# A change to a kernel

A Trainium2 kernel in raw Bass. Each change is traced through the code before it is run; then its result is given, and at the end why.

## The kernel

This version passes the check below. Parts that the changes do not touch are left out, as marked.

~~~python
from contextlib import ExitStack
import numpy as np
import concourse.bass as bass
from concourse import mybir
P = 128
OWN = P - 1
D = 256
H = 4
C = D // H
KD = D // P
BATCH = 16
ROWS = 32
VALS = D + H
BIG = float(2.0 ** 100)
LEAKY = 0.2
NORM_EPS = 1e-12
LN_EPS = 1e-5
SUM_EPS = 1e-16
NODE_AHEAD = 5
F32 = mybir.dt.float32
BF16 = mybir.dt.bfloat16
I32 = mybir.dt.int32
ALU = mybir.AluOpType
ACT = mybir.ActivationFunctionType
class Shapes:
    def __init__(self, nodes, edges, attrs):
        self.nodes, self.edges, self.attrs = nodes, edges, attrs
        self.tiles = -(-edges // OWN)
        self.blocks = -(-nodes // P)
        self.rows = self.blocks * P
        self.cols = self.tiles * OWN + 1
        self.ka = -(-attrs // 32) * 16
        self.front, self.behind = self.rows - 2, self.rows - 1
        assert nodes <= self.rows - 2 and BATCH % 2 == 0 and BATCH < ROWS
class Lane:
    def __init__(self, sem):
        self.sem, self.count, self.program, self.seen = sem, 0, [], {}
    def _add(self, build, after, sem, step):
        waits = []
        for mark in after:
            if mark is not None and self.seen.get(id(mark[0]), 0) < mark[1]:
                self.seen[id(mark[0])] = mark[1]
                waits.append(mark)
        self.program.append((waits, build, sem, step))
    def do(self, build, after=()):
        self._add(build, after, self.sem, 1)
        self.count += 1
        return self.sem, self.count
    def dma(self, build, slot, after=()):
        self._add(build, after, slot.sem, 16)
        slot.count += 16
        return slot.sem, slot.count
    def hold(self, after):
        self._add(None, after, None, 0)
    def play(self, eng):
        for waits, build, sem, step in self.program:
            for s, value in waits:
                eng.wait_ge(s, value)
            if build is not None:
                build(eng).then_inc(sem, step)
class Slot:
    def __init__(self, sem):
        self.sem, self.count = sem, 0
class Phase:
    def __init__(self, nc, name):
        self.nc, self.name, self.stack = nc, name, ExitStack()
    def __enter__(self):
        self.stack.__enter__()
        self.pe, self.dve, self.act, self.pool, self.sp = (
            Lane(self.sem(n)) for n in ("pe", "dve", "act", "pool", "sp"))
        return self
    def sb(self, name, shape, dtype=F32):
        return self.stack.enter_context(self.nc.sbuf_tensor(f"{self.name}_{name}", shape, dtype))
    def psum(self, name):
        return self.stack.enter_context(self.nc.psum_tensor(f"{self.name}_{name}", [P, 512], F32))
    def sem(self, name):
        return self.stack.enter_context(self.nc.semaphore(f"{self.name}_{name}_done"))
    def slots(self, name, n):
        return [Slot(self.sem(f"{name}{i}")) for i in range(n)]
    def __exit__(self, kind, *rest):
        if kind is None:
            with self.nc.Block() as block:
                for start, lane in ((block.tensor, self.pe), (block.vector, self.dve), (block.scalar, self.act),
                                    (block.gpsimd, self.pool), (block.sync, self.sp)):
                    start(lane.play)
        return self.stack.__exit__(kind, *rest)
def rows_of(table, index):
    return dict(in_=table, in_offset=bass.IndirectOffsetOnAxis(ap=index, axis=0))
def constants(nc, keep, t, s):
    k = {}
    def sb(name, shape, dtype=F32):
        k[name] = keep.enter_context(nc.sbuf_tensor(name, shape, dtype))
        return k[name]
    ident = sb("ident", [P, P])
# ... lines 95 to 106 left out
        pe, dve, pool, sp = ph.pe, ph.dve, ph.pool, ph.sp
        load = ph.slots("load", 5)
        got_src = sp.dma(lambda e: e.dma_start(src[:], t["src_cols"]), load[0])
        got_dst = sp.dma(lambda e: e.dma_start(dst[:], t["dst_cols"]), load[0])
        got_w = sp.dma(lambda e: e.dma_start(weight[:], t["weight_cols"]), load[0])
# ... lines 112 to 135 left out
        ends = [ph.sb(f"ends{i}", [P, P]) for i in range(2)]
# ... lines 137 to 139 left out
        copied = [None, None]
# ... lines 141 to 171 left out
def single_rows(nc, keep, t, s):
    batches = -(-s.tiles // BATCH)
    singles = keep.enter_context(nc.sbuf_tensor("singles", [1, batches, H * ROWS + 1], F32))
    with Phase(nc, "single") as ph:
        dve, sp = ph.dve, ph.sp
        ends = ph.sb("ends", [1, 2, s.tiles], I32)
        endf = ph.sb("endf", [1, 2, s.tiles])
        pen = ph.sb("pen", [1, s.tiles])
        load = ph.slots("load", 1)[0]
        sp.dma(lambda e: e.dma_start(ends[:, 0, :], t["dst_cols"][0:1, :]), load)
        m = sp.dma(lambda e: e.dma_start(ends[:, 1, :], t["dst_cols"][P - 1:P, :]), load)
        z = dve.do(lambda e: e.memset(singles[:], -BIG))
        m = dve.do(lambda e: e.tensor_copy(endf[:], ends[:]), [m])
        m = dve.do(lambda e: e.tensor_tensor(pen[:], endf[:, 0, :], endf[:, 1, :], ALU.not_equal), [m])
        m = dve.do(lambda e: e.tensor_scalar(pen[:], pen[:], -BIG, None, ALU.mult), [m])
        for j in range(batches):
            n = min(BATCH, s.tiles - j * BATCH)
            for h in range(H):
                dve.do(lambda e, j=j, n=n, h=h: e.tensor_copy(
                    singles[:, j, ROWS * h + 1:ROWS * h + 1 + n], pen[:, j * BATCH:j * BATCH + n]), [m, z])
    return singles
class RunSums:
    GROUP = 4
    PAIRS = 3
    RING = 2 * PAIRS
    def __init__(self, ph, k, s, width, table):
        self.ph, self.k, self.s, self.width, self.table = ph, k, s, width, table
        self.mask = ph.sb("run_mask", [P, self.RING, P])
        self.link = ph.sb("link_mask", [P, self.PAIRS, P])
        self.vals = ph.sb("vals", [P, self.RING, width])
        self.out = [[ph.psum(f"sum{u}{half}") for half in range(2)] for u in range(2)]
        self.rows = ph.sb("sum_rows", [P, 2, self.GROUP, width])
        self.stores = ph.slots("store", 2)
        self.summed = {}
        self.used = {}
        self.evac, self.stored = {}, {}
        self.view = table.rearrange("(t p) c -> p t c", p=P)
    def free(self, i):
        return self.used.get(i // 2 - self.PAIRS)
    def make_masks(self, i):
# ... lines 212 to 218 left out
        return dve.do(lambda e: e.tensor_scalar(
            self.link[:, i // 2 % self.PAIRS, :], k["slot_of"][:], k["link_end"][:, i:i + 1], None, ALU.is_le))
    def carry(self, p, after, scale=None):
        act, dve, v = self.ph.act, self.ph.dve, self.vals
        w, u = self.width, 2 * p % self.RING
# ... lines 224 to 231 left out
        return dve.do(lambda e: e.tensor_tensor(v[0:1, u, D:w], v[0:1, u, D:w], scale, ALU.mult), [m])
    def sum_first(self, p, after):
        i, out, w, u = 2 * p + 1, self.out[p % 2][1], self.width, (2 * p + 1) % self.RING
        if i < self.s.tiles:
            self.ph.pe.do(lambda e: e.matmul(
                out[:, 0:w], self.mask[:, u, :], self.vals[:, u, :], start=True, stop=False),
                after + [self.evac.get(i - 4)])
    def sum_rest(self, p, after):
        pe, w, u = self.ph.pe, self.width, 2 * p % self.RING
        first, second = self.out[p % 2]
        if 2 * p + 1 < self.s.tiles:
            self.summed[2 * p + 1] = pe.do(lambda e: e.matmul(
                second[:, 0:w], self.link[:, p % self.PAIRS, :], self.vals[:, u, :], start=False, stop=True), after)
        self.summed[2 * p] = self.used[p] = pe.do(lambda e: e.matmul(
            first[:, 0:w], self.mask[:, u, :], self.vals[:, u, :], start=True, stop=True),
            after + [self.evac.get(2 * p - 4)])
    def keep(self, p):
        if p < 0:
            return
        ph, w, grp, end = self.ph, self.width, self.GROUP, min(2 * p + 2, self.s.tiles)
        g = 2 * p // grp
        for i in range(end - 1, 2 * p - 1, -1):
            out = self.out[p % 2][i % 2]
            self.evac[i] = ph.act.do(lambda e, i=i, out=out: e.activation(
                self.rows[:, g % 2, i % grp, :], out[:, 0:w], ACT.Copy), [self.summed[i], self.stored.get(g - 2)])
        if end % grp == 0 or end == self.s.tiles:
            self.stored[g] = ph.sp.dma(lambda e: e.dma_start(
                self.view[:, g * grp:end, :], self.rows[:, g % 2, 0:end - g * grp, :]),
                self.stores[g % 2], [self.evac[2 * p]])
    def finish(self):
        self.ph.sp.hold([(x.sem, x.count) for x in self.stores])
def edge_pass_weighted(nc, k, t, s, table):
    with Phase(nc, "e0") as ph:
        pe, dve, act, pool, sp = ph.pe, ph.dve, ph.act, ph.pool, ph.sp
        AHEAD = 6
        x = ph.sb("x", [P, AHEAD, D])
        got = ph.slots("x", AHEAD)
        sums = RunSums(ph, k, s, D, table)
        ident = k["ident"]
        load = ph.slots("load", 1)[0]
        num = ph.sb("num", [P, s.tiles], I32)
        part = ph.sb("part", [P, s.tiles], I32)
        hi = ph.sb("hi", [P, s.tiles])
        lo = ph.sb("lo", [P, s.tiles])
# ... lines 276 to 278 left out
        count = ph.psum("count")
# ... lines 280 to 288 left out
        R = sums.RING
        for i in range(s.tiles + 4):
# ... lines 291 to 297 left out
                           [m_lo, m_io, counted.get(i - 4)])
                hot[i] = dve.do(lambda e, i=i: e.tensor_scalar(one_hi[:, i % 4, :], iota[:, 0:s.blocks], hi[:, i:i + 1],
                                                               None, ALU.is_equal), [m_hi, counted.get(i - 4)])
            p = (i - 3) // 2
            if i >= 3 and i % 2 == 1 and 2 * p < s.tiles:
                if p:
                    carried[p] = sums.carry(p, [weighted[2 * p]])
# ... lines 305 to 315 left out
                        count[0:s.blocks, 0:P], one_hi[:, n % 4, :], one_lo[:, n % 4, :],
                        start=(n == 0), stop=(n == s.tiles - 1)), [hot[n]])
                sums.keep(p - 1)
        sums.keep((s.tiles - 1) // 2)
        sums.finish()
        B = s.blocks
        cnt = ph.sb("cnt", [B, P])
        run = ph.sb("run", [B, P])
        before = ph.sb("before", [B, B])
# ... lines 325 to 339 left out
        m_has = pe.do(lambda e: e.transpose(small[:, 256:256 + B], has[:], ident[0:B, 0:B]), [m_has])
        dve.do(lambda e: e.tensor_copy(k["last_row"][:], small[:, 128:128 + B]), [m_has])
        dve.do(lambda e: e.tensor_copy(k["has_edge"][:], small[:, 256:256 + B]), [m_has])
def edge_pass_attention(nc, name, k, t, s, w_edge, kv_rows, q_rows, singles, table):
    CH = 8
    RUNS_READY = 8
    STEPS = 9
    LAG = BATCH + STEPS
    NV, NG, NE = LAG + 4, 12, 3
    ident = k["ident"]
    batches = -(-s.tiles // BATCH)
    T = s.tiles
    with Phase(nc, name) as ph:
        pe, dve, act, pool, sp = ph.pe, ph.dve, ph.act, ph.pool, ph.sp
        sums = RunSums(ph, k, s, VALS, table)
        we = ph.sb("we", [s.ka, 2, D])
        ea = ph.sb("ea", [s.ka, NE, 2, CH * OWN + 1])
        kv = ph.sb("kv", [P, NG, 2, D])
# ... lines 358 to 361 left out
        ex = ph.sb("ex", [P, 2, H, ROWS])
        pe_e = [ph.psum("e0"), ph.psum("e1")]
        back, small = ph.psum("back"), ph.psum("small")
        flat = small[:, 2 * H * ROWS:2 * H * ROWS + P]
        d_int = ph.sb("d_int", [P, 2, P], I32)
        d_f = ph.sb("d_f", [P, P])
        pen = ph.sb("pen", [P, 2, P + 1])
# ... lines 369 to 371 left out
        ends = ph.sb("ends", [P, 2])
        RW = H * ROWS
# ... lines 374 to 381 left out
        got_w = sp.dma(lambda e: e.dma_start(we[:], w_edge), w_slot)
# ... lines 383 to 391 left out
        st = {}
        pen_read, lr_read, ex_read = {}, {}, {}
        def load_attrs(c):
            n = min(CH, T - c * CH) * OWN + 1
            ea_mark[c] = sp.dma(lambda e: e.dma_start(
                ea[:, c % NE, :, 0:n], t["attr_cols"][:, :, c * CH * OWN:c * CH * OWN + n]),
                got_ea[c % NE], [ea_read.get(c - NE)])
        def gather(i):
            u = i % NG
            pool.dma(lambda e: e.indirect_dma_start(
                out=kv[:, u, :, :].rearrange("p a d -> p (a d)"), out_offset=None,
                **rows_of(kv_rows, k["src_sb"][:, i:i + 1])), got_rows[u], [v_written.get(i - NG), dots.get(i - NG)])
            gathered[i] = pool.dma(lambda e: e.indirect_dma_start(
                out=q[:, u, :], out_offset=None, **rows_of(q_rows, k["dst_sb"][:, i:i + 1])), got_rows[u])
        edge_done, gathered = {}, {}
        def edge_product(i):
            c, off = i // CH, (i % CH) * OWN
            for a in range(2):
                m = pe.do(lambda e, a=a: e.matmul(
                    pe_e[i % 2][:, 0:D], ea[:, c % NE, a, off:off + P], we[:, a, :], start=(a == 0), stop=(a == 1)),
                    [ea_mark[c], got_w, v_written.get(i - 2), kj_read.get(i - 2)])
            ea_read[c] = edge_done[i] = m
        def logits(i):
            m, j, r = edge_done[i], i // BATCH, i % BATCH + 1
            mk = kj_read[i] = dve.do(lambda e: e.tensor_tensor(
                kj[:, i % 2, :], kv[:, i % NG, 0, :], pe_e[i % 2][:, 0:D], ALU.add), [gathered[i], m, dots.get(i - 2)])
            v_written[i] = dve.do(lambda e: e.tensor_tensor(
                vj[:, i % NV, :], kv[:, i % NG, 1, :], pe_e[i % 2][:, 0:D], ALU.add), [v_read.get(i - NV)])
            for h in range(H):
                hs = slice(h * C, h * C + C)
                m = dve.do(lambda e, h=h, hs=hs: e.tensor_tensor_reduce(
                    kj[:, i % 2, hs], kj[:, i % 2, hs], q[:, i % NG, hs], 1.0, 0.0, ALU.mult, ALU.add,
                    logit[:, j % 2, h, r:r + 1]), [mk, z0, turned.get(j - 2)])
            dots[i] = m
# ... lines 426 to 439 left out
        st["dz"] = dve.do(lambda e: e.memset(d_int[:], 0))
        def forward(out, data, j, initial, after):
            return dve.do(lambda e: e.tensor_tensor_scan(
                out[:], pen[:, j % 2, 0:P], data, initial, ALU.add, ALU.max), after)
        def backward(out, data, j, initial, after):
            return dve.do(lambda e: e.tensor_tensor_scan(
                out[:, ::-1], pen[:, j % 2, 1:P + 1][:, ::-1], data[:, ::-1], initial, ALU.add, ALU.max), after)
        def setup_step(j, step):
# ... lines 448 to 473 left out
                st["outs"] = dve.do(lambda e: e.tensor_tensor_scan(
                    out_b[:, 1:2 + RW][:, ::-1], singles[:, j, :][:, ::-1], row_b[:, 1:2 + RW][:, ::-1], -BIG,
                    ALU.add, ALU.max), [*both, z4])
                st["fs"] = both[-1]
            elif step == 4:
                m = pe.do(lambda e: e.transpose(back[:, P:P + 1], out_f[0:1, 0:RW], ident[0:1, 0:1]),
                          [st["outs"], st["fs"], st.get("ends"), st.get("exc")])
                st["across"] = pe.do(lambda e: e.transpose(back[:, P + 1:P + 2], out_b[0:1, 2:2 + RW], ident[0:1, 0:1]), [m])
            elif step == 5:
                st["ends"] = dve.do(lambda e: e.tensor_copy(ends[:], back[:, P:P + 2]), [st["across"], st.get("mx")])
# ... lines 484 to 489 left out
                m = pe.do(lambda e: e.transpose(small[0:1, 0:RW], mx[:, 0:1], ident[:]), [st["mx"], *[st["outs"]]])
                st["edge_rows"] = pe.do(lambda e: e.transpose(small[0:1, RW:2 * RW], mx[:, P - 1:P], ident[:]), [m])
            elif step == 7:
                m = pe.do(lambda e: e.transpose(back[:, 0:P], lrj, ident[:]), [st["exp"], st.get("exc"), st["ends"]])
                lr_read[j] = m
                st["exc"] = ex_ready[j] = act.do(lambda e: e.activation(
                    ex[:, j % 2, :, :].rearrange("p h r -> p (h r)"), back[:, 0:P], ACT.Copy), [m, ex_read.get(j - 2)])
# ... lines 497 to 525 left out
        def sum_rest(p):
            sums.sum_rest(p, rest[p])
            sums.keep(p - 1)
# ... lines 529 to 535 left out
        AHEAD = NG - 3
# ... lines 537 to 539 left out
        for i in range(T + LAG + 4):
            if i < T:
# ... lines 542 to 548 left out
                    gather(i + AHEAD)
                if i + 1 < T:
                    edge_product(i + 1)
                logits(i)
            for j, step in todo.get(i, ()):
                setup_step(j, step)
            if 0 <= i - LAG < T:
                weigh(i - LAG)
# ... lines 557 to 560 left out
                sum_rest((n - 3) // 2)
        sums.keep((T - 1) // 2)
        sums.finish()
class NodeTools:
    def __init__(self, ph, k):
        self.ph, self.k = ph, k
        self.stats = ph.sb("stats", [P, 2, 6])
        self.mv = ph.sb("mv", [P, 2, 2])
        self.rs = ph.sb("rs", [P, 2])
        self.eps = ph.sb("eps", [P, 1])
        self.eps_ok = ph.dve.do(lambda e: e.memset(self.eps[:], LN_EPS))
        self.read = {}
    def spread(self, b, x, after):
        dve, act, u = self.ph.dve, self.ph.act, b % 2
        m = dve.do(lambda e: e.bn_stats(self.stats[:, u, :], x), [*after, self.read.get(b - 2)])
        m = dve.do(lambda e: e.bn_aggr(self.mv[:, u, :], self.stats[:, u, :]), [m])
        return act.do(lambda e: e.activation(self.rs[:, u:u + 1], self.mv[:, u, 1:2], ACT.Sqrt, bias=self.eps[:, 0:1]),
                      [m, self.eps_ok])
    def normalize(self, b, out, x, after):
        dve, u = self.ph.dve, b % 2
        m = dve.do(lambda e: e.reciprocal(self.rs[:, u:u + 1], self.rs[:, u:u + 1]), after)
        self.read[b] = dve.do(lambda e: e.tensor_scalar(
            out, x, self.mv[:, u, 0:1], self.rs[:, u:u + 1], ALU.subtract, ALU.mult), [m])
        return self.read[b]
class Turn:
    def __init__(self, ph, k, name):
        self.ph, self.k = ph, k
        self.psum = ph.psum(f"{name}_turn")
        self.cols = ph.sb(f"{name}_cols", [P, 2, KD, P])
        self.copied, self.used = {}, {}
    def __call__(self, b, x, after):
        ph, u = self.ph, b % 2
        for a in range(KD):
            m = ph.pe.do(lambda e, a=a: e.transpose(
                self.psum[:, a * P:(a + 1) * P], x[:, a * P:(a + 1) * P], self.k["ident"][:]),
                [*after, self.copied.get(b - 1)])
        self.copied[b] = ph.act.do(lambda e: e.activation(
            self.cols[:, u, :, :].rearrange("p a n -> p (a n)"), self.psum[:, 0:KD * P], ACT.Copy),
            [m, self.used.get(b - 2)])
        return self.copied[b]
class Project:
    def __init__(self, ph, k, s, t, conv, turn, tables):
        self.ph, self.turn, self.tables = ph, turn, tables
        self.w = ph.sb("w_proj", [P, KD, 4 * D])
        self.bias = ph.sb("b_proj", [P, 4 * D])
        self.psum = [ph.psum("proj0"), ph.psum("proj1")]
        self.rows = ph.sb("proj_rows", [P, 2, 4 * D])
        self.stores = ph.slots("proj", 2)
        load = ph.slots("proj_w", 1)[0]
        ph.sp.dma(lambda e: e.dma_start(self.w[:], t[f"w_proj{conv}"]), load)
        self.got = ph.sp.dma(lambda e: e.dma_start(self.bias[:], t[f"b_proj{conv}"].to_broadcast([P, 4 * D])), load)
        self.done, self.added, self.stored = {}, {}, {}
    def products(self, b, cols_ready):
        ph, u = self.ph, b % 2
        for half in range(2):
            cs = slice(half * 2 * D, (half + 1) * 2 * D)
            for a in range(KD):
                m = ph.pe.do(lambda e, a=a, cs=cs, half=half: e.matmul(
                    self.psum[half][:, 0:2 * D], self.turn.cols[:, u, a, :], self.w[:, a, cs],
                    start=(a == 0), stop=(a == KD - 1)), [cols_ready, self.got, self.added.get((b - 1, half))])
            self.done[b, half] = self.turn.used[b] = m
    def biased(self, b, half):
        ph, u, cs = self.ph, b % 2, slice(half * 2 * D, (half + 1) * 2 * D)
        kv, qs = self.tables
        m = self.added[b, half] = ph.dve.do(lambda e: e.tensor_tensor(
            self.rows[:, u, cs], self.psum[half][:, 0:2 * D], self.bias[:, cs], ALU.add),
            [self.done[b, half], self.stored.get(b - 2)])
        r = slice(b * P, (b + 1) * P)
        if half == 0:
            ph.sp.dma(lambda e: e.dma_start(kv[r, :], self.rows[:, u, 0:2 * D]), self.stores[u], [m])
        else:
            ph.sp.dma(lambda e: e.dma_start(qs[0][r, :], self.rows[:, u, 2 * D:3 * D]), self.stores[u], [m])
            self.stored[b] = ph.sp.dma(lambda e: e.dma_start(qs[1][r, :], self.rows[:, u, 3 * D:4 * D]), self.stores[u])
    def finish(self):
        self.ph.sp.hold([(x.sem, x.count) for x in self.stores])
def gather_sums(ph, k, s, width, table):
    buf = ph.sb("agg", [P, NODE_AHEAD, width])
    slots = ph.slots("agg", NODE_AHEAD)
    marks, read = {}, {}
    def fetch(b):
        if b < s.blocks:
            marks[b] = ph.pool.dma(lambda e: e.indirect_dma_start(
                out=buf[:, b % NODE_AHEAD, :], out_offset=None, **rows_of(table, k["last_row"][:, b:b + 1])),
                slots[b % NODE_AHEAD], [read.get(b - NODE_AHEAD)])
    return buf, marks, read, fetch
def node_pass_resnorm(nc, k, t, s, sums_table, x1_table, tables):
    with Phase(nc, "n0") as ph:
        pe, dve, act, sp = ph.pe, ph.dve, ph.act, ph.sp
        tools = NodeTools(ph, k)
        agg, agg_got, agg_read, fetch = gather_sums(ph, k, s, D, sums_table)
        w12 = ph.sb("w12", [P, 2, KD, D])
        bias = ph.sb("bias", [P, 2, D])
        x = ph.sb("x", [P, NODE_AHEAD, D])
        xt = ph.sb("xt", [P, NODE_AHEAD, KD, P])
        y = ph.sb("y", [P, 2, D])
        nb = ph.sb("nb", [P, 2, D])
        o = ph.sb("o", [P, 2, D])
        o2 = ph.sb("o2", [P, 2, D])
        x1 = ph.sb("x1", [P, 3, D])
        ss = ph.sb("ss", [P, 2])
        lin = [ph.psum("lin0"), ph.psum("lin1")]
        turn_y, turn_x = Turn(ph, k, "y"), Turn(ph, k, "x")
        project = Project(ph, k, s, t, 1, turn_x, tables)
        load_w = ph.slots("w", 1)[0]
        sp.dma(lambda e: e.dma_start(w12[:, 0, :, :], t["w1"]), load_w)
        sp.dma(lambda e: e.dma_start(w12[:, 1, :, :], t["w2"]), load_w)
        sp.dma(lambda e: e.dma_start(bias[:, 0, :], t["b1"].to_broadcast([P, D])), load_w)
        m_w = sp.dma(lambda e: e.dma_start(bias[:, 1, :], t["b2"].to_broadcast([P, D])), load_w)
        m_bias = dve.do(lambda e: e.tensor_tensor(bias[:, 0, :], bias[:, 0, :], bias[:, 1, :], ALU.add), [m_w])
        got_x, stores = ph.slots("x", NODE_AHEAD), ph.slots("x1", 3)
        x_mark, x_read, lin_read, lin_done, x1_done, x1_stored, o_read = {}, {}, {}, {}, {}, {}, {}
        def load(b):
            if b < s.blocks:
                u = b % NODE_AHEAD
                sp.dma(lambda e: e.dma_start(x[:, u, :], t["x_rows"][b * P:(b + 1) * P, :]), got_x[u],
                       [x_read.get(b - NODE_AHEAD), lin_done.get(b - NODE_AHEAD)])
                x_mark[b] = sp.dma(lambda e: e.dma_start(xt[:, u, :, :], t["x_cols"][:, :, b * P:(b + 1) * P]), got_x[u])
                fetch(b)
        y_done, o_done, roots = {}, {}, {}
        def neighbours(b):
            u = b % 2
            m = agg_read[b] = dve.do(lambda e: e.tensor_scalar(
                nb[:, u, :], agg[:, b % NODE_AHEAD, :], k["has_edge"][:, b:b + 1], None, ALU.mult), [agg_got[b]])
            m = dve.do(lambda e: e.tensor_tensor(y[:, u, :], nb[:, u, :], x[:, b % NODE_AHEAD, :], ALU.mult),
                       [m, x_mark[b], turn_y.copied.get(b - 2)])
            y_done[b] = dve.do(lambda e: e.tensor_tensor(y[:, u, :], y[:, u, :], nb[:, u, :], ALU.add), [m])
        def linear_own(b):
            u = b % 2
            for a in range(KD):
                pe.do(lambda e, a=a: e.matmul(lin[u][:, 0:D], xt[:, b % NODE_AHEAD, a, :], w12[:, 0, a, :], start=(a == 0), stop=False),
                      [x_mark[b], m_w, lin_read.get(b - 2)])
        def linear_neighbours(b, cols):
            u = b % 2
            for a in range(KD):
                m = pe.do(lambda e, a=a: e.matmul(lin[u][:, 0:D], turn_y.cols[:, u, a, :], w12[:, 1, a, :],
                                                  start=False, stop=(a == KD - 1)), [cols])
            lin_done[b] = turn_y.used[b] = m
        def leaky(b):
            u = b % 2
            m = lin_read[b] = dve.do(lambda e: e.tensor_tensor(o[:, u, :], lin[u][:, 0:D], bias[:, 0, :], ALU.add),
                                     [lin_done[b], m_bias, o_read.get(b - 2)])
            o_done[b] = dve.do(lambda e: e.scalar_tensor_tensor(
                o2[:, u, :], o[:, u, :], LEAKY, o[:, u, :], ALU.mult, ALU.max), [m])
        def norm(b):
            u = b % 2
            q = act.do(lambda e: e.activation(o[:, u, :], o2[:, u, :], ACT.Square, accum_out=ss[:, u:u + 1]), [o_done[b]])
            roots[b] = act.do(lambda e: e.activation(ss[:, u:u + 1], ss[:, u:u + 1], ACT.Sqrt), [q])
        def residual(b):
            u = b % 2
            q = dve.do(lambda e: e.tensor_scalar(ss[:, u:u + 1], ss[:, u:u + 1], NORM_EPS, None, ALU.max), [roots[b]])
            q = dve.do(lambda e: e.reciprocal(ss[:, u:u + 1], ss[:, u:u + 1]), [q])
            m = x_read[b] = dve.do(lambda e: e.scalar_tensor_tensor(
                o[:, u, :], o2[:, u, :], ss[:, u:u + 1], x[:, b % NODE_AHEAD, :], ALU.mult, ALU.add), [q])
            roots[b] = tools.spread(b, o[:, u, :], [m])
        def normalized(b):
            u, v = b % 2, b % 3
            m = x1_done[b] = o_read[b] = tools.normalize(
                b, x1[:, v, :], o[:, u, :], [roots[b], x1_stored.get(b - 3), turn_x.copied.get(b - 3)])
            x1_stored[b] = sp.dma(lambda e: e.dma_start(x1_table[b * P:(b + 1) * P, :], x1[:, v, :]), stores[v], [m])
        B = s.blocks
# ... lines 721 to 723 left out
        for b in range(B + 2):
# ... lines 725 to 727 left out
                cols_x = turn_x(b - 2, x1[:, (b - 2) % 3, :], [x1_done[b - 2]])
            if b < B:
                cols_y = turn_y(b, y[:, b % 2, :], [y_done[b]])
                linear_own(b)
            if 0 <= b - 1 < B:
                norm(b - 1)
            if b + 1 < B:
                neighbours(b + 1)
            if b >= 2:
                project.products(b - 2, cols_x)
            if b < B:
                linear_neighbours(b, cols_y)
            if 0 <= b - 1 < B:
                residual(b - 1)
            if b >= 2:
# ... lines 743 to 749 left out
        sp.hold([(x.sem, x.count) for x in stores])
def conv_rows(ph, k, s, sums_table, skip_table):
    agg, agg_got, agg_read, fetch = gather_sums(ph, k, s, VALS, sums_table)
    skip = ph.sb("skip", [P, NODE_AHEAD, D])
    got = ph.slots("skip", NODE_AHEAD)
    rec = ph.sb("rec", [P, 2, H])
    rows = ph.sb("rows", [P, 2, D])
    marks, read, used = {}, {}, {}
    def load(b):
        if b < s.blocks:
            fetch(b)
            marks[b] = ph.sp.dma(lambda e: e.dma_start(skip[:, b % NODE_AHEAD, :], skip_table[b * P:(b + 1) * P, :]),
                                 got[b % NODE_AHEAD], [read.get(b - NODE_AHEAD)])
# ... lines 763 to 772 left out
    return load, rows, rows_ready, used
def node_pass_hidden(nc, k, t, s, sums_table, skip_table, tables):
    with Phase(nc, "n1") as ph:
        load, rows, rows_ready, used = conv_rows(ph, k, s, sums_table, skip_table)
        turn = Turn(ph, k, "h")
        project = Project(ph, k, s, t, 2, turn, tables)
        done = {}
        def hidden(b):
            m = rows_ready(b)
            done[b] = ph.dve.do(lambda e: e.tensor_scalar(
                rows[:, b % 2, :], rows[:, b % 2, :], 0.0, None, ALU.max), [m])
        def turned(b):
            used[b] = turn(b, rows[:, b % 2, :], [done[b]])
        for b in range(NODE_AHEAD):
            load(b)
        for b in range(min(2, s.blocks)):
            hidden(b)
        turned(0)
        for b in range(s.blocks):
            if b + 1 < s.blocks:
                turned(b + 1)
            if b + 2 < s.blocks:
                hidden(b + 2)
            project.products(b, used[b])
            project.biased(b, 0)
            project.biased(b, 1)
            load(b + NODE_AHEAD)
        project.finish()
def node_pass_last(nc, k, t, s, sums_table, skip_table, x1_table, out):
    with Phase(nc, "n2") as ph:
        tools = NodeTools(ph, k)
        load, rows, rows_ready, used = conv_rows(ph, k, s, sums_table, skip_table)
        x1 = ph.sb("x1", [P, NODE_AHEAD, D])
        y = ph.sb("y", [P, 2, D])
        got, stores = ph.slots("x1", NODE_AHEAD), ph.slots("out", 2)
        marks, read, stored = {}, {}, {}
        def load_all(b):
            load(b)
            if b < s.blocks:
                marks[b] = ph.sp.dma(lambda e: e.dma_start(x1[:, b % NODE_AHEAD, :], x1_table[b * P:(b + 1) * P, :]),
                                     got[b % NODE_AHEAD], [read.get(b - NODE_AHEAD)])
        roots = {}
        def residual(b):
            u = b % 2
            m = rows_ready(b)
            m = read[b] = ph.dve.do(lambda e: e.tensor_tensor(
                rows[:, u, :], rows[:, u, :], x1[:, b % NODE_AHEAD, :], ALU.add), [m, marks[b]])
            roots[b] = tools.spread(b, rows[:, u, :], [m])
        for b in range(NODE_AHEAD):
            load_all(b)
        residual(0)
        for b in range(s.blocks):
            if b + 1 < s.blocks:
                residual(b + 1)
            u, n = b % 2, min(P, s.nodes - b * P)
            m = used[b] = tools.normalize(b, y[:, u, :], rows[:, u, :], [roots[b], stored.get(b - 2)])
            stored[b] = ph.sp.dma(lambda e, b=b, u=u, n=n: e.dma_start(out[b * P:b * P + n, :], y[0:n, u, :]),
                                  stores[u], [m])
            load_all(b + NODE_AHEAD)
        ph.sp.hold([(x.sem, x.count) for x in stores])
def build(nc, t, s, out):
    def scratch(name, shape):
        return nc.dram_tensor(name, shape, F32, kind="Internal").ap()
    slots = s.tiles * P
    sums0 = scratch("sums0", [slots, D])
    sums = [scratch(f"sums{c}", [slots, VALS]) for c in (1, 2)]
    x1 = scratch("x1_rows", [s.rows, D])
    kv = [scratch(f"kv{c}", [s.rows, 2 * D]) for c in (1, 2)]
    q = [scratch(f"q{c}", [s.rows, D]) for c in (1, 2)]
    skip = [scratch(f"skip{c}", [s.rows, D]) for c in (1, 2)]
    with ExitStack() as keep:
        k = constants(nc, keep, t, s)
        singles = single_rows(nc, keep, t, s)
        edge_pass_weighted(nc, k, t, s, sums0)
        node_pass_resnorm(nc, k, t, s, sums0, x1, (kv[0], (q[0], skip[0])))
        edge_pass_attention(nc, "e1", k, t, s, t["w_edge1"], kv[0], q[0], singles, sums[0])
        node_pass_hidden(nc, k, t, s, sums[0], skip[0], (kv[1], (q[1], skip[1])))
        edge_pass_attention(nc, "e2", k, t, s, t["w_edge2"], kv[1], q[1], singles, sums[1])
        node_pass_last(nc, k, t, s, sums[1], skip[1], x1, out)
def lay_out(x, src, dst, edge_attr_194, edge_weight, L0_gnn_W1, L0_gnn_b1, L0_gnn_W2, L0_gnn_b2, **conv):
    n, e, f = x.shape[0], src.shape[0], edge_attr_194.shape[1]
    s = Shapes(n, e, f)
    def slots(a, front, behind):
        line = np.full(s.cols, behind, a.dtype)
        line[0], line[1:1 + e] = front, a
        return np.ascontiguousarray(line[np.arange(s.tiles)[:, None] * OWN + np.arange(P)[None, :]])
    def halves(w, rows):
        full = np.zeros((rows * -(-w.shape[0] // rows), w.shape[1]), w.dtype)
        full[:w.shape[0]] = w
        return np.ascontiguousarray(full.reshape(-1, rows, w.shape[1]).transpose(1, 0, 2))
    dst_rows = slots(dst, s.front, s.behind)
    dst_next = dst_rows.copy()
    dst_next[:, 0] = dst_rows[:, 1]
    x_rows = np.zeros((s.rows, x.shape[1]), x.dtype)
    x_rows[:n] = x
    attr = np.zeros((2 * s.ka, s.cols), edge_attr_194.dtype)
    attr[:f, 1:1 + e] = edge_attr_194.T
    t = {
        "dst_rows": dst_rows,
        "dst_cols": np.ascontiguousarray(dst_rows.T),
        "dst_next_cols": np.ascontiguousarray(dst_next.T),
        "src_cols": np.ascontiguousarray(slots(src, 0, 0).T),
        "weight_cols": np.ascontiguousarray(slots(edge_weight, 0, 0).T),
        "x_rows": x_rows,
        "x_cols": halves(x_rows.T, P),
        "attr_cols": np.ascontiguousarray(attr.reshape(2, s.ka, s.cols).transpose(1, 0, 2)),
        "w1": halves(L0_gnn_W1.T, P), "w2": halves(L0_gnn_W2.T, P),
        "b1": L0_gnn_b1[None, :], "b2": L0_gnn_b2[None, :],
    }
    for c in (1, 2):
        g = lambda name: conv[f"L1_gnn_{name}{c}"]
        t[f"w_proj{c}"] = halves(np.concatenate([g("Wk"), g("Wv"), g("Wq"), g("Ws")], axis=1), P)
        t[f"b_proj{c}"] = np.concatenate([g("bk"), g("bv"), g("bq"), g("bs")])[None, :]
        t[f"w_edge{c}"] = halves(g("We"), s.ka)
    return s, {name: np.ascontiguousarray(a) for name, a in t.items()}
def kernel(**inputs):
# ... lines 889 to 892 left out
    t = {name: nc.dram_tensor(name, a.shape, mybir.dt.from_np(a.dtype), kind="ExternalInput").ap()
         for name, a in arrays.items()}
    out = nc.dram_tensor("out", (s.nodes, D), F32, kind="ExternalOutput").ap()
# ... lines 896 to 899 left out
~~~

## The check

Each version is built for the chip and then run in the instruction-level simulator with its race detector on. The run must end, and the outputs must be finite and agree with the reference within bounds. A version can fail by a data race, a semaphore race, a deadlock, NaN or inf, wrong values, a read of memory that it has not written, or a refusal by the build. The simulator fills memory that was never written with NaN and refuses most reads of bytes that still belong to an earlier tile.

## Change 1, to the kernel above

~~~diff
--- before.py
+++ after.py
@@ -260,13 +260,55 @@
                 self.stores[g % 2], [self.evac[2 * p]])
     def finish(self):
         self.ph.sp.hold([(x.sem, x.count) for x in self.stores])
-def edge_pass_weighted(nc, k, t, s, table):
+class BlockProduct:
+    def __init__(self, ph, s, cols, w, biases, table, psum):
+        self.ph, self.s, self.cols_table, self.table, self.psum = ph, s, cols, table, psum
+        self.cols = ph.sb("block_cols", [P, 2, KD, P])
+        self.w = ph.sb("block_w", [P, KD, D])
+        self.bias = ph.sb("block_bias", [P, len(biases), D])
+        self.rows = ph.sb("block_rows", [P, 2, D])
+        self.loads, self.stores = ph.slots("block_cols", 2), ph.slots("block_rows", 2)
+        slot = ph.slots("block_w", 1)[0]
+        self.got_w = ph.sp.dma(lambda e: e.dma_start(self.w[:], w), slot)
+        for n, bias in enumerate(biases):
+            self.got_w = ph.sp.dma(lambda e, n=n, bias=bias: e.dma_start(
+                self.bias[:, n, :], bias.to_broadcast([P, D])), slot)
+        self.got_bias = self.got_w
+        for n in range(1, len(biases)):
+            self.got_bias = ph.dve.do(lambda e, n=n: e.tensor_tensor(
+                self.bias[:, 0, :], self.bias[:, 0, :], self.bias[:, n, :], ALU.add), [self.got_bias])
+        self.got, self.product, self.added, self.stored = {}, {}, {}, {}
+        self.load(0)
+    def due(self, i):
+        return range(i * self.s.blocks // self.s.tiles, (i + 1) * self.s.blocks // self.s.tiles)
+    def load(self, b):
+        if b < self.s.blocks:
+            self.got[b] = self.ph.sp.dma(lambda e: e.dma_start(
+                self.cols[:, b % 2, :, :], self.cols_table[:, :, b * P:(b + 1) * P]),
+                self.loads[b % 2], [self.product.get(b - 2)])
+    def multiply(self, b):
+        self.load(b + 1)
+        for a in range(KD):
+            m = self.ph.pe.do(lambda e, a=a: e.matmul(
+                self.psum, self.cols[:, b % 2, a, :], self.w[:, a, :], start=(a == 0), stop=(a == KD - 1)),
+                [self.got[b], self.got_w, self.added.get(b - 1)])
+        self.product[b] = m
+    def add(self, b):
+        self.added[b] = self.ph.dve.do(lambda e: e.tensor_tensor(
+            self.rows[:, b % 2, :], self.psum, self.bias[:, 0, :], ALU.add),
+            [self.product[b], self.got_bias, self.stored.get(b - 2)])
+        self.stored[b] = self.ph.sp.dma(lambda e: e.dma_start(
+            self.table[b * P:(b + 1) * P, :], self.rows[:, b % 2, :]), self.stores[b % 2], [self.added[b]])
+    def finish(self):
+        self.ph.sp.hold([(x.sem, x.count) for x in self.stores])
+def edge_pass_weighted(nc, k, t, s, table, own_table):
     with Phase(nc, "e0") as ph:
         pe, dve, act, pool, sp = ph.pe, ph.dve, ph.act, ph.pool, ph.sp
         AHEAD = 6
         x = ph.sb("x", [P, AHEAD, D])
         got = ph.slots("x", AHEAD)
         sums = RunSums(ph, k, s, D, table)
+        own = BlockProduct(ph, s, t["x_cols"], t["w1"], [t["b1"], t["b2"]], own_table, ph.psum("own")[:, 0:D])
         ident = k["ident"]
         load = ph.slots("load", 1)[0]
         num = ph.sb("num", [P, s.tiles], I32)
@@ -298,6 +340,8 @@
                            [m_lo, m_io, counted.get(i - 4)])
                 hot[i] = dve.do(lambda e, i=i: e.tensor_scalar(one_hi[:, i % 4, :], iota[:, 0:s.blocks], hi[:, i:i + 1],
                                                                None, ALU.is_equal), [m_hi, counted.get(i - 4)])
+                for b in own.due(i):
+                    own.multiply(b)
             p = (i - 3) // 2
             if i >= 3 and i % 2 == 1 and 2 * p < s.tiles:
                 if p:
@@ -316,8 +360,11 @@
                         count[0:s.blocks, 0:P], one_hi[:, n % 4, :], one_lo[:, n % 4, :],
                         start=(n == 0), stop=(n == s.tiles - 1)), [hot[n]])
                 sums.keep(p - 1)
+            for b in own.due(i - 1) if 0 < i <= s.tiles else ():
+                own.add(b)
         sums.keep((s.tiles - 1) // 2)
         sums.finish()
+        own.finish()
         B = s.blocks
         cnt = ph.sb("cnt", [B, P])
         run = ph.sb("run", [B, P])
@@ -340,7 +387,7 @@
         m_has = pe.do(lambda e: e.transpose(small[:, 256:256 + B], has[:], ident[0:B, 0:B]), [m_has])
         dve.do(lambda e: e.tensor_copy(k["last_row"][:], small[:, 128:128 + B]), [m_has])
         dve.do(lambda e: e.tensor_copy(k["has_edge"][:], small[:, 256:256 + B]), [m_has])
-def edge_pass_attention(nc, name, k, t, s, w_edge, kv_rows, q_rows, singles, table):
+def edge_pass_attention(nc, name, k, t, s, w_edge, kv_rows, q_rows, singles, table, skip_of):
     CH = 8
     RUNS_READY = 8
     STEPS = 9
@@ -362,6 +409,8 @@
         ex = ph.sb("ex", [P, 2, H, ROWS])
         pe_e = [ph.psum("e0"), ph.psum("e1")]
         back, small = ph.psum("back"), ph.psum("small")
+        cols, w_skip, b_skip, skip_table = skip_of
+        skip = BlockProduct(ph, s, cols, w_skip, [b_skip], skip_table, back[:, 2 * P:2 * P + D])
         flat = small[:, 2 * H * ROWS:2 * H * ROWS + P]
         d_int = ph.sb("d_int", [P, 2, P], I32)
         d_f = ph.sb("d_f", [P, P])
@@ -549,7 +598,11 @@
                     gather(i + AHEAD)
                 if i + 1 < T:
                     edge_product(i + 1)
+                for b in skip.due(i):
+                    skip.multiply(b)
                 logits(i)
+            for b in skip.due(i - 1) if 0 < i <= T else ():
+                skip.add(b)
             for j, step in todo.get(i, ()):
                 setup_step(j, step)
             if 0 <= i - LAG < T:
@@ -561,6 +614,7 @@
                 sum_rest((n - 3) // 2)
         sums.keep((T - 1) // 2)
         sums.finish()
+        skip.finish()
 class NodeTools:
     def __init__(self, ph, k):
         self.ph, self.k = ph, k
@@ -587,7 +641,7 @@
         self.ph, self.k = ph, k
         self.psum = ph.psum(f"{name}_turn")
         self.cols = ph.sb(f"{name}_cols", [P, 2, KD, P])
-        self.copied, self.used = {}, {}
+        self.copied, self.used, self.kept = {}, {}, {}
     def __call__(self, b, x, after):
         ph, u = self.ph, b % 2
         for a in range(KD):
@@ -596,43 +650,41 @@
                 [*after, self.copied.get(b - 1)])
         self.copied[b] = ph.act.do(lambda e: e.activation(
             self.cols[:, u, :, :].rearrange("p a n -> p (a n)"), self.psum[:, 0:KD * P], ACT.Copy),
-            [m, self.used.get(b - 2)])
+            [m, self.used.get(b - 2), self.kept.get(b - 2)])
         return self.copied[b]
 class Project:
+    PARTS = (0, 2 * D), (2 * D, 3 * D)
     def __init__(self, ph, k, s, t, conv, turn, tables):
         self.ph, self.turn, self.tables = ph, turn, tables
-        self.w = ph.sb("w_proj", [P, KD, 4 * D])
-        self.bias = ph.sb("b_proj", [P, 4 * D])
+        self.w = ph.sb("w_proj", [P, KD, 3 * D])
+        self.bias = ph.sb("b_proj", [P, 3 * D])
         self.psum = [ph.psum("proj0"), ph.psum("proj1")]
-        self.rows = ph.sb("proj_rows", [P, 2, 4 * D])
-        self.stores = ph.slots("proj", 2)
+        self.rows = ph.sb("proj_rows", [P, 2, 3 * D])
+        self.stores, self.col_stores = ph.slots("proj", 2), ph.slots("cols", 2)
         load = ph.slots("proj_w", 1)[0]
-        ph.sp.dma(lambda e: e.dma_start(self.w[:], t[f"w_proj{conv}"]), load)
-        self.got = ph.sp.dma(lambda e: e.dma_start(self.bias[:], t[f"b_proj{conv}"].to_broadcast([P, 4 * D])), load)
+        ph.sp.dma(lambda e: e.dma_start(self.w[:], t[f"w_proj{conv}"][:, :, 0:3 * D]), load)
+        self.got = ph.sp.dma(lambda e: e.dma_start(self.bias[:], t[f"b_proj{conv}"][:, 0:3 * D].to_broadcast([P, 3 * D])), load)
         self.done, self.added, self.stored = {}, {}, {}
     def products(self, b, cols_ready):
         ph, u = self.ph, b % 2
-        for half in range(2):
-            cs = slice(half * 2 * D, (half + 1) * 2 * D)
+        kv, q, cols = self.tables
+        self.turn.kept[b] = ph.sp.dma(lambda e: e.dma_start(
+            cols[:, :, b * P:(b + 1) * P], self.turn.cols[:, u, :, :]), self.col_stores[u], [cols_ready])
+        for half, (lo, hi) in enumerate(self.PARTS):
             for a in range(KD):
-                m = ph.pe.do(lambda e, a=a, cs=cs, half=half: e.matmul(
-                    self.psum[half][:, 0:2 * D], self.turn.cols[:, u, a, :], self.w[:, a, cs],
+                m = ph.pe.do(lambda e, a=a, half=half, lo=lo, hi=hi: e.matmul(
+                    self.psum[half][:, 0:hi - lo], self.turn.cols[:, u, a, :], self.w[:, a, lo:hi],
                     start=(a == 0), stop=(a == KD - 1)), [cols_ready, self.got, self.added.get((b - 1, half))])
             self.done[b, half] = self.turn.used[b] = m
     def biased(self, b, half):
-        ph, u, cs = self.ph, b % 2, slice(half * 2 * D, (half + 1) * 2 * D)
-        kv, qs = self.tables
+        ph, u, (lo, hi) = self.ph, b % 2, self.PARTS[half]
         m = self.added[b, half] = ph.dve.do(lambda e: e.tensor_tensor(
-            self.rows[:, u, cs], self.psum[half][:, 0:2 * D], self.bias[:, cs], ALU.add),
+            self.rows[:, u, lo:hi], self.psum[half][:, 0:hi - lo], self.bias[:, lo:hi], ALU.add),
             [self.done[b, half], self.stored.get(b - 2)])
-        r = slice(b * P, (b + 1) * P)
-        if half == 0:
-            ph.sp.dma(lambda e: e.dma_start(kv[r, :], self.rows[:, u, 0:2 * D]), self.stores[u], [m])
-        else:
-            ph.sp.dma(lambda e: e.dma_start(qs[0][r, :], self.rows[:, u, 2 * D:3 * D]), self.stores[u], [m])
-            self.stored[b] = ph.sp.dma(lambda e: e.dma_start(qs[1][r, :], self.rows[:, u, 3 * D:4 * D]), self.stores[u])
+        self.stored[b] = ph.sp.dma(lambda e: e.dma_start(
+            self.tables[half][b * P:(b + 1) * P, :], self.rows[:, u, lo:hi]), self.stores[u], [m])
     def finish(self):
-        self.ph.sp.hold([(x.sem, x.count) for x in self.stores])
+        self.ph.sp.hold([(x.sem, x.count) for x in self.stores + self.col_stores])
 def gather_sums(ph, k, s, width, table):
     buf = ph.sb("agg", [P, NODE_AHEAD, width])
     slots = ph.slots("agg", NODE_AHEAD)
@@ -643,15 +695,14 @@
                 out=buf[:, b % NODE_AHEAD, :], out_offset=None, **rows_of(table, k["last_row"][:, b:b + 1])),
                 slots[b % NODE_AHEAD], [read.get(b - NODE_AHEAD)])
     return buf, marks, read, fetch
-def node_pass_resnorm(nc, k, t, s, sums_table, x1_table, tables):
+def node_pass_resnorm(nc, k, t, s, sums_table, own_table, x1_table, tables):
     with Phase(nc, "n0") as ph:
         pe, dve, act, sp = ph.pe, ph.dve, ph.act, ph.sp
         tools = NodeTools(ph, k)
         agg, agg_got, agg_read, fetch = gather_sums(ph, k, s, D, sums_table)
-        w12 = ph.sb("w12", [P, 2, KD, D])
-        bias = ph.sb("bias", [P, 2, D])
+        w2 = ph.sb("w2", [P, KD, D])
         x = ph.sb("x", [P, NODE_AHEAD, D])
-        xt = ph.sb("xt", [P, NODE_AHEAD, KD, P])
+        own = ph.sb("own", [P, NODE_AHEAD, D])
         y = ph.sb("y", [P, 2, D])
         nb = ph.sb("nb", [P, 2, D])
         o = ph.sb("o", [P, 2, D])
@@ -662,19 +713,15 @@
         turn_y, turn_x = Turn(ph, k, "y"), Turn(ph, k, "x")
         project = Project(ph, k, s, t, 1, turn_x, tables)
         load_w = ph.slots("w", 1)[0]
-        sp.dma(lambda e: e.dma_start(w12[:, 0, :, :], t["w1"]), load_w)
-        sp.dma(lambda e: e.dma_start(w12[:, 1, :, :], t["w2"]), load_w)
-        sp.dma(lambda e: e.dma_start(bias[:, 0, :], t["b1"].to_broadcast([P, D])), load_w)
-        m_w = sp.dma(lambda e: e.dma_start(bias[:, 1, :], t["b2"].to_broadcast([P, D])), load_w)
-        m_bias = dve.do(lambda e: e.tensor_tensor(bias[:, 0, :], bias[:, 0, :], bias[:, 1, :], ALU.add), [m_w])
+        m_w = sp.dma(lambda e: e.dma_start(w2[:], t["w2"]), load_w)
         got_x, stores = ph.slots("x", NODE_AHEAD), ph.slots("x1", 3)
         x_mark, x_read, lin_read, lin_done, x1_done, x1_stored, o_read = {}, {}, {}, {}, {}, {}, {}
         def load(b):
             if b < s.blocks:
                 u = b % NODE_AHEAD
                 sp.dma(lambda e: e.dma_start(x[:, u, :], t["x_rows"][b * P:(b + 1) * P, :]), got_x[u],
-                       [x_read.get(b - NODE_AHEAD), lin_done.get(b - NODE_AHEAD)])
-                x_mark[b] = sp.dma(lambda e: e.dma_start(xt[:, u, :, :], t["x_cols"][:, :, b * P:(b + 1) * P]), got_x[u])
+                       [x_read.get(b - NODE_AHEAD), lin_read.get(b - NODE_AHEAD)])
+                x_mark[b] = sp.dma(lambda e: e.dma_start(own[:, u, :], own_table[b * P:(b + 1) * P, :]), got_x[u])
                 fetch(b)
         y_done, o_done, roots = {}, {}, {}
         def neighbours(b):
@@ -684,21 +731,16 @@
             m = dve.do(lambda e: e.tensor_tensor(y[:, u, :], nb[:, u, :], x[:, b % NODE_AHEAD, :], ALU.mult),
                        [m, x_mark[b], turn_y.copied.get(b - 2)])
             y_done[b] = dve.do(lambda e: e.tensor_tensor(y[:, u, :], y[:, u, :], nb[:, u, :], ALU.add), [m])
-        def linear_own(b):
+        def linear(b, cols):
             u = b % 2
             for a in range(KD):
-                pe.do(lambda e, a=a: e.matmul(lin[u][:, 0:D], xt[:, b % NODE_AHEAD, a, :], w12[:, 0, a, :], start=(a == 0), stop=False),
-                      [x_mark[b], m_w, lin_read.get(b - 2)])
-        def linear_neighbours(b, cols):
-            u = b % 2
-            for a in range(KD):
-                m = pe.do(lambda e, a=a: e.matmul(lin[u][:, 0:D], turn_y.cols[:, u, a, :], w12[:, 1, a, :],
-                                                  start=False, stop=(a == KD - 1)), [cols])
+                m = pe.do(lambda e, a=a: e.matmul(lin[u][:, 0:D], turn_y.cols[:, u, a, :], w2[:, a, :],
+                                                  start=(a == 0), stop=(a == KD - 1)), [cols, m_w, lin_read.get(b - 2)])
             lin_done[b] = turn_y.used[b] = m
         def leaky(b):
             u = b % 2
-            m = lin_read[b] = dve.do(lambda e: e.tensor_tensor(o[:, u, :], lin[u][:, 0:D], bias[:, 0, :], ALU.add),
-                                     [lin_done[b], m_bias, o_read.get(b - 2)])
+            m = lin_read[b] = dve.do(lambda e: e.tensor_tensor(o[:, u, :], lin[u][:, 0:D], own[:, b % NODE_AHEAD, :], ALU.add),
+                                     [lin_done[b], x_mark[b], o_read.get(b - 2)])
             o_done[b] = dve.do(lambda e: e.scalar_tensor_tensor(
                 o2[:, u, :], o[:, u, :], LEAKY, o[:, u, :], ALU.mult, ALU.max), [m])
         def norm(b):
@@ -728,7 +770,6 @@
                 cols_x = turn_x(b - 2, x1[:, (b - 2) % 3, :], [x1_done[b - 2]])
             if b < B:
                 cols_y = turn_y(b, y[:, b % 2, :], [y_done[b]])
-                linear_own(b)
             if 0 <= b - 1 < B:
                 norm(b - 1)
             if b + 1 < B:
@@ -736,7 +777,7 @@
             if b >= 2:
                 project.products(b - 2, cols_x)
             if b < B:
-                linear_neighbours(b, cols_y)
+                linear(b, cols_y)
             if 0 <= b - 1 < B:
                 residual(b - 1)
             if b >= 2:
@@ -834,20 +875,22 @@
     def scratch(name, shape):
         return nc.dram_tensor(name, shape, F32, kind="Internal").ap()
     slots = s.tiles * P
-    sums0 = scratch("sums0", [slots, D])
+    sums0, own = scratch("sums0", [slots, D]), scratch("own_rows", [s.rows, D])
     sums = [scratch(f"sums{c}", [slots, VALS]) for c in (1, 2)]
     x1 = scratch("x1_rows", [s.rows, D])
     kv = [scratch(f"kv{c}", [s.rows, 2 * D]) for c in (1, 2)]
     q = [scratch(f"q{c}", [s.rows, D]) for c in (1, 2)]
+    cols = [scratch(f"cols{c}", [P, KD, s.rows]) for c in (1, 2)]
     skip = [scratch(f"skip{c}", [s.rows, D]) for c in (1, 2)]
+    skip_of = [(cols[c], t[f"w_proj{c + 1}"][:, :, 3 * D:], t[f"b_proj{c + 1}"][:, 3 * D:], skip[c]) for c in (0, 1)]
     with ExitStack() as keep:
         k = constants(nc, keep, t, s)
         singles = single_rows(nc, keep, t, s)
-        edge_pass_weighted(nc, k, t, s, sums0)
-        node_pass_resnorm(nc, k, t, s, sums0, x1, (kv[0], (q[0], skip[0])))
-        edge_pass_attention(nc, "e1", k, t, s, t["w_edge1"], kv[0], q[0], singles, sums[0])
-        node_pass_hidden(nc, k, t, s, sums[0], skip[0], (kv[1], (q[1], skip[1])))
-        edge_pass_attention(nc, "e2", k, t, s, t["w_edge2"], kv[1], q[1], singles, sums[1])
+        edge_pass_weighted(nc, k, t, s, sums0, own)
+        node_pass_resnorm(nc, k, t, s, sums0, own, x1, (kv[0], q[0], cols[0]))
+        edge_pass_attention(nc, "e1", k, t, s, t["w_edge1"], kv[0], q[0], singles, sums[0], skip_of[0])
+        node_pass_hidden(nc, k, t, s, sums[0], skip[0], (kv[1], q[1], cols[1]))
+        edge_pass_attention(nc, "e2", k, t, s, t["w_edge2"], kv[1], q[1], singles, sums[1], skip_of[1])
         node_pass_last(nc, k, t, s, sums[1], skip[1], x1, out)
 def lay_out(x, src, dst, edge_attr_194, edge_weight, L0_gnn_W1, L0_gnn_b1, L0_gnn_W2, L0_gnn_b2, **conv):
     n, e, f = x.shape[0], src.shape[0], edge_attr_194.shape[1]
~~~

### Trace

1. Hunks in order.
- New class `BlockProduct`: SBUF `block_cols` [128,2,2,128], `block_w`, `block_bias`, `block_rows`; semaphores `block_cols0/1`, `block_rows0/1`, `block_w0`; a PSUM region passed in.
- `edge_pass_weighted`: new bank `own`, `own.multiply` for `due(i)`, `own.add` for `due(i - 1)`, `own.finish()`.
- `edge_pass_attention`: `skip` uses `back[:, 2 * P:2 * P + D]`, columns 256..511 of bank `back`; `skip.multiply`, `skip.add`, `skip.finish()`.
- `Turn`: new `kept` marks in the ScalarE copy's waits.
- `Project`: width 3*D, parts (0,512) and (512,768), a new store of `turn.cols` into `cols` on `col_stores`.
- `node_pass_resnorm`: `w2` and `own` replace `w12`, `bias`, `xt`; `linear_own` is removed; `linear` is one group.
- `build`: tables `own_rows`, `cols1/2`, and `skip_of`.

2. Does `due` cover every block once? The ranges `i*B//T .. (i+1)*B//T` for i = 0..T-1 join into 0..B-1. The sizes are not printed. For B ≤ T each `due(i)` holds zero or one block. For B > T two multiplies would share a trip with `added.get(b - 1)` still None. An edge count above the node count gives T ≥ B, and the trace continues with that case.

3. Order of `multiply(b)` and `add(b-1)` in program text. `multiply` for `due(i)` is written at trip i, and `add` for the same block is written at trip i+1, after that trip's multiplies. Example with B/T = 1/2: due(0) is empty, due(1)={0}, due(2) is empty, due(3)={1}. Then add(0) is written at trip 2 and multiply(1) at trip 3, so `added.get(0)` exists and the wait is real. With B/T above 1/2, for example 2/3: due(1)={0}, due(2)={1}. At trip 2, multiply(1) is written before add(0), `added.get(0)` is None, and the matmul overwrites the region before VectorE reads it. The kernel keeps a ring of batches of 16 tiles, which suits many tiles, but the ratio is not printed. This stays a conditional fault.

4. Rings of `BlockProduct`. `load(b + 1)` waits on `product.get(b - 1)`, the last reader of that slot. Semaphore `loads[b % 2]` goes 16 for block 0 and 32 for block 2, and block 2's load is issued only after product 0, which waited for 16. `add(b)` waits `stored.get(b - 2)` before it rewrites `rows`. `got_w` is the last mark on its slot, 48 with two biases and 32 with one, so it covers all DMAs on that slot. The bias sum waits on it, and `add` waits on `got_bias`. These rings hold.

5. Bank count. In e0: four `sum` banks, `count`, `small` (allocated in lines left out) and now `own`, which gives seven by the printed names. In e1/e2: four `sum` banks, `e0`, `e1`, `back`, `small`, eight in all, with no new one. Whether e0 has further banks is in lines left out.

6. Bank `own` in e0. It is written by TensorE in `multiply` and read by VectorE in `add`. `add` waits on `product[b]`, and `multiply` waits on `added[b-1]` under step 3's condition. No other engine names this bank, and its `start=True` cannot touch the open `count` group, which sits in another bank.

7. Bank `back` in the attention pass. Existing users in `setup_step`:
- step 4: TensorE transposes into `back[:, P:P + 1]` and `back[:, P + 1:P + 2]`;
- step 5: VectorE `tensor_copy(ends[:], back[:, P:P + 2])`;
- step 7: TensorE transposes into `back[:, 0:P]`, waiting `st["exp"]`, `st.get("exc")`, `st["ends"]`; ScalarE then copies `back[:, 0:P]` into `ex`, waiting `m` and `ex_read`.

The passing code guards these by bank: step 4 waits `st.get("exc")` although its columns 128..129 are disjoint from 0..127, and step 7 waits `st["ends"]`. The Trainium skill, page "PSUM — Partial Sum Buffer", states that any two engines on one bank × quadrant collide even at disjoint columns, and that guards must go by bank. All these accesses span 128 partitions (RW = 4*32 = 128).

8. Are the new matmuls ordered against the readers of `back`? `multiply` waits only `got[b]`, `got_w`, `added.get(b - 1)`. Suppose step 7 of batch j is written at trip i0. The ScalarE copy `exc` follows the transpose. The next skip matmul on the TensorE lane is written at a later trip i1. It is ordered after `exc` only if the TensorE lane has already waited on a ScalarE mark at or past `exc`, or on another lane's mark that did. Between them TensorE has `edge_product(i + 1)`, waiting `v_written.get(i - 1)` and `kj_read.get(i - 1)`. For i1 = i0+1 these come from `logits(i0)`, written before `setup_step` at trip i0, so they precede `exc`. `sum_first` and `sum_rest` wait `evac.get(i - 4)`, a ScalarE mark two pairs old. A skip multiply that lands just after step 7 therefore has no printed order against `exc`. The same holds after step 5: `ends` at trip i0 comes after `logits(i0)` on VectorE, and a multiply at trip i0+1 has waited only for marks of `logits(i0)`.

9. Is `add` ordered against the transposes and ScalarE? `add(b)` at trip i reads columns 256..511 and waits `product[b]`, `got_bias`, `stored`. It is written just before `setup_step` of trip i. If step 4 falls on that trip, its transposes wait `st["outs"]` and `st["fs"]` from step 3, which precede the add when step 3 lies on an earlier trip. If step 7 falls there, it waits `st["exp"]` and `st["ends"]`, both earlier. TensorE then writes the bank, and ScalarE reads it, with nothing ordering them against the VectorE read. The `todo` map is left out. Steps 4, 5 and 7 recur every batch of 16 trips, and skip blocks recur every T/B trips over the whole pass. Each batch offers several such trips, so at least one coincidence across all batches is very likely.

10. Accumulation bits. The two skip matmuls (`start=(a == 0)`, `stop=(a == KD - 1)`) are adjacent on the TensorE lane, so no transpose falls inside the group. The values would be sound if the bank were guarded.

11. `Turn` and `Project`. The `cols` store waits `cols_ready`, and the copy for b waits `kept.get(b - 2)`. In n1, `turned(b + 1)` needs `kept[b - 1]`, set in `products(b - 1)` on the previous trip. In n0, `turn_x(b - 2)` needs `kept[b - 4]`, set two trips earlier. `stored[b]` is first the half-0 mark (16) and then the half-1 mark (32). `biased(b, half)` waits `stored.get(b - 2)`, the full 32, which covers both DMAs in flight. `finish` holds `col_stores`, so `cols1/2` are written for all B blocks before the next phase loads them. Part widths 512 and 256 fit a bank.

12. `node_pass_resnorm`. `own` is read in `leaky`, whose mark `lin_read` now guards the reload. The guard sits on the first DMA, and the second is issued after it by the same sequencer. The removed `linear_own` carried waits on `m_w` and `lin_read.get(b - 2)`, and both moved to `linear`. `own_rows` holds x·W1 + b1 + b2 for all rows and is complete at `own.finish()`. The sum in `leaky` equals the old one. `skip` equals cols·Ws + bs from columns 768..1023.

13. Weighing. The first two phases look clean under step 3's condition, and if that condition failed the result would also be an unordered access. In e1 the skip product shares bank `back` with guarded transposes, a ScalarE read and a VectorE read, with no wait against any of them. The forecast is a PSUM bank conflict reported as a data race in the first attention pass.

Verdict before the run: it fails with a data race (chance of passing: 12 in 100).

### Result

The version failed with a data race.

~~~text
PsumBankConflict: PSUM bank conflict (core 0): DVE READ(e1_back) and the earlier PE WRITE(e1_back) both use PSUM bank 6, partitions 0-31, and nothing orders them: the earlier instruction is PE instruction #4986 and engine DVE is only synchronized with PE instructions through #4981.
Prior Instruction I-24185 :  PE Matmult wait:S[e1_pe_done]>=2415 out=[dt.float32@e1_back_set+129:[[512, 128], [1, 1]]] in=[dt.float32@ident_set:[[128, 1], [1, 1]], dt.float32@e1_out_b_set+2:[[130, 1], [1, 128]]] start_tensor_calc=True stop_tensor_calc=True is_transpose=True tile_size=(32, 128) tile_position=(0, 0)  update:S[e1_pe_done]++1
Current Instruction I-33862 : DVE TensorTensor wait:S[e1_block_rows0_done]>=288 out=[dt.float32@e1_block_rows_set:[[512, 128], [1, 256]]] in=[dt.float32@e1_back_set+256:[[512, 128], [1, 256]], dt.float32@e1_block_bias_set:[[256, 128], [1, 256]]] op=AluOpType.add  update:S[e1_dve_done]++1
~~~

## Trying a fix

Step 9 found it: the VectorE `add` reading `e1_back_set+256` meets step 4's `out_b` transpose at `+129`, PE #4986, while DVE is synchronized only through #4981. Step 8's missing multiply waits belong to the same repair, which must order every user of `back` by bank.

~~~diff
--- before.py
+++ after.py
@@ -287,10 +287,10 @@
                 self.cols[:, b % 2, :, :], self.cols_table[:, :, b * P:(b + 1) * P]),
                 self.loads[b % 2], [self.product.get(b - 2)])
-    def multiply(self, b):
+    def multiply(self, b, after=()):
         self.load(b + 1)
         for a in range(KD):
             m = self.ph.pe.do(lambda e, a=a: e.matmul(
                 self.psum, self.cols[:, b % 2, a, :], self.w[:, a, :], start=(a == 0), stop=(a == KD - 1)),
-                [self.got[b], self.got_w, self.added.get(b - 1)])
+                [self.got[b], self.got_w, self.added.get(b - 1), *after])
         self.product[b] = m
     def add(self, b):
@@ -527,5 +527,5 @@
             elif step == 4:
                 m = pe.do(lambda e: e.transpose(back[:, P:P + 1], out_f[0:1, 0:RW], ident[0:1, 0:1]),
-                          [st["outs"], st["fs"], st.get("ends"), st.get("exc")])
+                          [st["outs"], st["fs"], st.get("ends"), st.get("exc"), st.get("skip")])
                 st["across"] = pe.do(lambda e: e.transpose(back[:, P + 1:P + 2], out_b[0:1, 2:2 + RW], ident[0:1, 0:1]), [m])
             elif step == 5:
@@ -540,5 +540,6 @@
                 st["edge_rows"] = pe.do(lambda e: e.transpose(small[0:1, RW:2 * RW], mx[:, P - 1:P], ident[:]), [m])
             elif step == 7:
-                m = pe.do(lambda e: e.transpose(back[:, 0:P], lrj, ident[:]), [st["exp"], st.get("exc"), st["ends"]])
+                m = pe.do(lambda e: e.transpose(back[:, 0:P], lrj, ident[:]),
+                          [st["exp"], st.get("exc"), st["ends"], st.get("skip")])
                 lr_read[j] = m
                 st["exc"] = ex_ready[j] = act.do(lambda e: e.activation(
@@ -600,8 +601,9 @@
                     edge_product(i + 1)
                 for b in skip.due(i):
-                    skip.multiply(b)
+                    skip.multiply(b, [st.get("ends"), st.get("exc")])
                 logits(i)
-            for b in skip.due(i - 1) if 0 < i <= T else ():
-                skip.add(b)
+                for b in skip.due(i):
+                    skip.add(b)
+                    st["skip"] = skip.added[b]
             for j, step in todo.get(i, ()):
                 setup_step(j, step)
~~~

Each multiply now follows the last `ends` and `exc` reads, and its add comes before any `setup_step`, so step 5 also follows the product. Both kinds of transpose wait for the last add. All waits name marks recorded earlier in program text, so no cycle arises. The remaining risks are a use of `back` in a left-out line and a fault in a later phase; the existing guards list only `ends` and `exc`, which makes the first unlikely. Chance of passing: 87 in 100.

The patched version stopped with an error in the simulator.

~~~text
RuntimeError: Attempt to update semaphore #107 n2_x14_done but uncleared and last updated by setup_load2_done
~~~

### A second try, on top of the first

The bank conflict in e1 is gone, and the run now reaches phase `n2`, so the first fault had hidden another. The message says that #107, now `n2_x14_done`, still holds what `setup_load2_done` left in it. Each `Phase` takes new semaphores and gives them back without clearing them; likely the unused numbers ran out in n2. Change 1 takes 19 more: five for each of three `BlockProduct`s and two `col_stores` for each of two `Project`s. In n2, `x14` is followed only by `out0` and `out1`, so the overflow is likely small. A repair must take fewer numbers, or clear those reused. Ten slots held in `keep`, their counts running on across phases, replace 15 of `BlockProduct` and 10 of `Project`, a net saving of 15. `BlockProduct.finish` also waits for its loads.

~~~diff
--- before.py
+++ after.py
@@ -268,6 +268,6 @@
         self.bias = ph.sb("block_bias", [P, len(biases), D])
         self.rows = ph.sb("block_rows", [P, 2, D])
-        self.loads, self.stores = ph.slots("block_cols", 2), ph.slots("block_rows", 2)
-        slot = ph.slots("block_w", 1)[0]
+        self.slots = s.block_slots
+        self.loads, self.stores, slot = self.slots[0:2], self.slots[2:4], self.slots[4]
         self.got_w = ph.sp.dma(lambda e: e.dma_start(self.w[:], w), slot)
         for n, bias in enumerate(biases):
@@ -301,5 +301,5 @@
             self.table[b * P:(b + 1) * P, :], self.rows[:, b % 2, :]), self.stores[b % 2], [self.added[b]])
     def finish(self):
-        self.ph.sp.hold([(x.sem, x.count) for x in self.stores])
+        self.ph.sp.hold([(x.sem, x.count) for x in self.slots])
 def edge_pass_weighted(nc, k, t, s, table, own_table):
     with Phase(nc, "e0") as ph:
@@ -663,6 +663,5 @@
         self.psum = [ph.psum("proj0"), ph.psum("proj1")]
         self.rows = ph.sb("proj_rows", [P, 2, 3 * D])
-        self.stores, self.col_stores = ph.slots("proj", 2), ph.slots("cols", 2)
-        load = ph.slots("proj_w", 1)[0]
+        self.stores, self.col_stores, load = s.proj_slots[0:2], s.proj_slots[2:4], s.proj_slots[4]
         ph.sp.dma(lambda e: e.dma_start(self.w[:], t[f"w_proj{conv}"][:, :, 0:3 * D]), load)
         self.got = ph.sp.dma(lambda e: e.dma_start(self.bias[:], t[f"b_proj{conv}"][:, 0:3 * D].to_broadcast([P, 3 * D])), load)
@@ -888,4 +887,6 @@
     with ExitStack() as keep:
         k = constants(nc, keep, t, s)
+        s.block_slots = [Slot(keep.enter_context(nc.semaphore(f"block{i}_done"))) for i in range(5)]
+        s.proj_slots = [Slot(keep.enter_context(nc.semaphore(f"proj{i}_done"))) for i in range(5)]
         singles = single_rows(nc, keep, t, s)
         edge_pass_weighted(nc, k, t, s, sums0, own)
~~~

The patched version takes 15 fewer semaphore numbers, leaving only 4 of the 19 extra ones, which should move all of `n2` off used numbers. Counts never restart, and `SP` alone raises the shared slots, so their marks stay valid from phase to phase. The new risk is that a shared slot needs the earlier phase to be finished; the holds and the end of each `Block` should give that. How numbers are handed out is inferred, and `n2` may still hide a fault. Chance of passing: 84 in 100.

The patched version passed the check.

The run bears out that fewer semaphore numbers clear the second error; how numbers are handed out stays a guess, partly at left-out lines. The two patches together cure both faults in the simulator; the patched version was not run on a chip. Given up: the one-trip lag between skip multiply and add. The longer hold in `BlockProduct.finish` was not tested alone. `edge_pass_weighted` keeps its lagged `own.add`, step 3's conditional fault.

## Why change 1 failed

The deciding rule comes from the Trainium skill, "PSUM — Partial Sum Buffer": two engines that access one bank × quadrant at the same time collide even at disjoint columns. Before the change the printed readers of `back` were covered: the `ends` copy waits `st["across"]`, the `exc` copy waits its transpose, and the transposes wait for both readers. On a chip an overlap raises `PSUM_COLLISION` and can corrupt the read (not run).

The second fault has its own rule, read from the message: a semaphore taken again under a new name may not be raised while it still holds what the earlier name left in it. The printed `Phase` clears none, so a change that adds semaphores needs enough unused numbers, must clear the reused numbers that still hold a count, or must share slots whose counts run on.

The trace in hindsight. Step 9 decided the first fault, on step 7's bank rule. The message names step 4's transpose and the add, with the transpose as the earlier instruction of the run; it does not print their trips. Steps 2, 3, 5 and 9 rested on unprinted sizes, banks and `todo`. The runs close step 5's bank doubt, and step 3's fault was not reported in e0; the patched version removes it from the attention pass as long as no trip has two blocks due, and leaves it conditional in e0. Step 8's conditional fault, the multiply against `ends` and `exc`, went unreported, but the patched version guards it. Step 1 listed the new semaphores of `BlockProduct` and the trace counted banks, but it never counted semaphores over all phases. The bank conflict hid that second fault until `n2` ran.

To carry over. When a new matmul output is placed in free columns of a PSUM bank already in use, list every engine's access to that bank in the same 32-partition quadrants. Check that both the new write and the new read are ordered, in both directions, against each access from another engine. When a change adds semaphores, count them over the whole program as well.
